# A change to a kernel

A Trainium2 kernel in Tile for eight cores. Each change is traced through the code before it is run; then its result is given, and at the end why.

## The inputs

From the reference program:

~~~python
kernel_name = 'mk_decoder_preln_d1_seqx_r8_3c7f6a'
~~~

The reference program's inputs, by name, type and shape, before any split over the cores:

~~~text
x: bfloat16 [64, 128, 128]
ctx_1024: bfloat16 [64, 77, 128]
L0_attn_Wq: bfloat16 [128, 128]
L0_attn_bq: bfloat16 [128]
L0_attn_Wk: bfloat16 [128, 128]
L0_attn_bk: bfloat16 [128]
L0_attn_Wv: bfloat16 [128, 128]
L0_attn_bv: bfloat16 [128]
L0_attn_Wo: bfloat16 [128, 128]
L0_attn_bo: bfloat16 [128]
L0_xattn_Wq: bfloat16 [16, 128, 8]
L0_xattn_bq: bfloat16 [16, 8]
L0_xattn_Wk: bfloat16 [16, 128, 8]
L0_xattn_bk: bfloat16 [16, 8]
L0_xattn_Wv: bfloat16 [16, 128, 8]
L0_xattn_bv: bfloat16 [16, 8]
L0_xattn_Wo: bfloat16 [128, 128]
L0_xattn_bo: bfloat16 [128]
L0_ffn_router_w: bfloat16 [128, 8]
L0_ffn_up_w: bfloat16 [7, 128, 512]
L0_ffn_gate_w: bfloat16 [7, 128, 512]
L0_ffn_down_w: bfloat16 [7, 512, 128]
L0_ffn_shared_up_w: bfloat16 [128, 512]
L0_ffn_shared_gate_w: bfloat16 [128, 512]
L0_ffn_shared_down_w: bfloat16 [512, 128]
~~~

## The kernel

This version passes the check below. Parts that the changes do not touch are left out, as marked.

~~~python
import numpy as np
import ml_dtypes
import concourse.bass as bass
from concourse import mybir
from concourse.libnrt import get_dma_mask_from_physical, logical_to_physical_core_id, PhysicalAddress
BF = mybir.dt.bfloat16
F32 = mybir.dt.float32
I32 = mybir.dt.int32
U16 = mybir.dt.uint16
ACT = mybir.ActivationFunctionType
OP = mybir.AluOpType
AX = mybir.AxisListType
PSUM = bass.MemoryType.PSUM
ALL = ("core_a", "core_b", "hbm")
NB, S, D, H, DH, T = 8, 128, 128, 16, 8, 77
NE, HID = 8, 512
RW = 132
NOV = 7
SCALE = DH ** -0.5
SHIFT = 32.0
BOUND2 = ((74.0 + SHIFT) / SCALE) ** 2
def input_shard_spec():
    return {"x": (ALL, None, None), "ctx_1024": (ALL, None, None)}
def _consts():
# ... lines 25 to 41 left out
    rows = [1024 * e8, 8 - e8,
            np.tile(128 * (s7 + 1), (7, 1)).ravel(),
# ... lines 44 to 47 left out
    cr = np.concatenate([np.tile(row, (128, 1)), p[:, None] + 128.0 * e8[None, :]], 1).astype(np.float32)
    ci = np.tile(np.arange(1024, dtype=np.float16), (128, 1))
    return cb, cf, cr, ci
def kernel(tc, ins, outs):
# ... lines 52 to 54 left out
    NR = cr_np.shape[1]
# ... lines 56 to 59 left out
    disp = nc.dram_tensor("disp", [NE * 1024, RW], U16)
    from contextlib import ExitStack
    with ExitStack() as es:
        cp = es.enter_context(tc.tile_pool(name="const", bufs=1))
        wk = es.enter_context(tc.tile_pool(name="work", bufs=2))
        x_sb = cp.tile([128, NB, D], BF, name="x_sb")
        xr = ins["x"][:, :, :].rearrange("b s d -> s b d")
        cb = cp.tile([128, 512], BF, name="cb")
        cf = cp.tile([128, 260], F32, name="cf")
        wq = cp.tile([128, 4, 128], BF, name="wq")
        brow = cp.tile([1, 8, 128], BF, name="brow")
        ctx_sb = cp.tile([T, NB, D], BF, name="ctx_sb")
        xw = cp.tile([128, 4, 128], BF, name="xw")
        rw = cp.tile([128, NE], BF, name="rw")
        upw = cp.tile([128, NE, HID], BF, name="upw")
        gtw = cp.tile([128, NE, HID], BF, name="gtw")
        dnw = cp.tile([128, NE, 4, D], BF, name="dnw")
        def row(eng, i, ap):
            eng.dma_start(brow[:, i], ap.rearrange("(o d) -> o d", o=1))
        crow = cp.tile([128, 2, 128], BF, name="crow")
        rrow = cp.tile([128, 4, 128], BF, name="rrow")
        nc.vector.memset(rrow[:], 0.0)
        ones256 = cp.tile([128, 256], BF, name="ones256")
# ... lines 83 to 107 left out
        cr = cp.tile([128, NR], F32, name="cr")
        nc.sync.dma_start(cr[:], cr_d[:, :])
        zz = cp.tile([128, 14 * RW], U16, name="zz")
# ... lines 111 to 120 left out
        ci = cp.tile([128, 1024], mybir.dt.float16, name="ci")
# ... lines 122 to 128 left out
        wT = cp.tile([128, 6, 128], BF, name="wT")
        bcol = cp.tile([128, 8], F32, name="bcol")
        bcb = cp.tile([128, 6], BF, name="bcb")
        x1 = cp.tile([128, NB, D], F32, name="x1")
        x2 = cp.tile([128, NB, D], F32, name="x2")
        yT = cp.tile([128, 3, NB * S], BF, name="yT")
        vm = cp.tile([128, NB, H, 9], BF, name="vm")
        kT = cp.tile([128, NB * S], BF, name="kT")
        qbd = cp.tile([128, 2, 4, NB * S], BF, name="qbd")
        ctxT = cp.tile([128, NB * T], BF, name="ctxT")
        kxT = cp.tile([128, NB * T], BF, name="kxT")
        vx = cp.tile([T, NB, H, 9], BF, name="vx")
        rls = cp.tile([128, 8, 2, H], F32, name="rls")
        warm = cp.tile([128, 128], BF, name="warm")
        nc.vector.memset(warm[:], 0.0)
        gb = cp.tile([128, 8], F32, name="gb")
        kxm = cp.tile([128, 1], F32, name="kxm")
        half = cp.tile([128, 2], F32, name="half")
        nc.gpsimd.memset(half[:], -0.5)
        eps = cp.tile([128, 1], F32, name="eps")
# ... lines 149 to 151 left out
        stage = cp.tile([128, 8, NB * D], BF, name="stage")
        with tc.tile_pool(name="pt", bufs=1, space=PSUM) as pt, tc.tile_pool(name="spool", bufs=2, space=PSUM) as spool, \
                tc.tile_pool(name="opool", bufs=1, space=PSUM) as opool, tc.tile_pool(name="fpool", bufs=1, space=PSUM) as fpool, tc.tile_pool(name="ppool", bufs=8) as ppool, tc.tile_pool(name="hp", bufs=6) as hp:
            one11 = ones256[0:1, 0:1]
            def bias_cols(ps, lo, idx):
                for i, bi in enumerate(idx):
                    nc.tensor.matmul(ps[:, lo + i:lo + i + 1], brow[:, bi], one11, start=True, stop=True)
            def wprep_qk():
                wps = pt.tile([128, 512], F32, name="wps", tag="pa")
                nc.tensor.matmul(wps[:, 0:256], wq[:, 0], rot2, start=True, stop=True)
                nc.tensor.matmul(wps[:, 256:512], wq[:, 1], rot2, start=True, stop=True)
                fill(4)
                nc.scalar.copy(wT[:, 0:2].rearrange("p a b -> p (a b)"), wps[:, 0:256])
                nc.vector.tensor_copy(wT[:, 2:4].rearrange("p a b -> p (a b)"), wps[:, 256:512])
                b_ = rrow[0:1, 2:4].rearrange("p w (h z d) -> p (w h) z d", z=2, d=4)
                r_ = rrow[0:1, 0:2].rearrange("p w (h z d) -> p (w h) z d", z=2, d=4)
                nc.gpsimd.tensor_scalar(r_[:, :, 0], b_[:, :, 1], -1.0, 1.0, op0=OP.mult, op1=OP.mult)
                nc.gpsimd.tensor_copy(r_[:, :, 1], b_[:, :, 0])
            fpt = [fpool.tile([128, 512], F32, name="fp", tag="fp")]
            wtile = fpt[0][:, 384:512]
            def fill(n):
                for i in range(n):
                    nc.tensor.matmul(wtile, warm[:], warm[:], start=True, stop=True)
            def wprep_vo():
                wps = pt.tile([128, 512], F32, name="wps2", tag="pa")
                nc.tensor.matmul(wps[:, 0:128], wq[:, 2], ident, start=True, stop=True)
                nc.tensor.matmul(wps[:, 128:256], wq[:, 3], ident, start=True, stop=True)
                nc.scalar.copy(wT[:, 4:6].rearrange("p a b -> p (a b)"), wps[:, 0:256])
            def wprep_x1():
                bps = pt.tile([128, 512], F32, name="bps2", tag="pa")
                bias_cols(bps, 0, [4, 2, 6])
                late.append(lambda: nc.scalar.copy(bcol[:, 4:5], bps[:, 0:1]))
                late.append(lambda: nc.scalar.copy(bcb[:, 4:6], bps[:, 1:3]))
            def wprep_x2():
                bps = pt.tile([128, 512], F32, name="bps3", tag="pa")
                nc.tensor.matmul(bps[0:1, 0:128], bcb[:, 4:5], wT[:, 5], start=True, stop=True)
                nc.tensor.matmul(bps[0:1, 128:256], bcb[:, 5:6], xw[:, 3], start=True, stop=True)
                late.append(lambda: nc.scalar.copy(crow[0:1].rearrange("p a b -> p (a b)"), bps[0:1, 0:256]))
            def ln_stats(src, ps, fin=True):
                n = 2 * len(ps)
                mv = wk.tile([128, 6, 2], F32, name="mv", bufs=6)
                st = wk.tile([128, 6, 6], F32, name="st", bufs=4)
                for i in range(n):
                    nc.vector.bn_stats(st[:, i], src[:, 2 * ps[0] + i])
                for i in range(n):
                    nc.vector.bn_aggr(mv[:, i], st[:, i])
                rstd = wk.tile([128, 6], F32, name="rstd", bufs=6)
                if fin:
                    ln_rstd(mv, rstd, n)
                return mv, rstd
            def ln_parts(src, p):
                mv = wk.tile([128, 6, 2], F32, name="mv", bufs=6)
                st = wk.tile([128, 6, 6], F32, name="st", bufs=4)
                rstd = wk.tile([128, 6], F32, name="rstd", bufs=6)
                nc.vector.bn_stats(st[:, 0], src[:, 2 * p])
                return [lambda: nc.vector.bn_stats(st[:, 1], src[:, 2 * p + 1]), lambda: nc.vector.bn_aggr(mv[:, 0], st[:, 0]),
                        lambda: nc.vector.bn_aggr(mv[:, 1], st[:, 1])], (mv, rstd)
            def ln_rstd(mv, rstd, n=2):
                lv = wk.tile([128, 6], F32, name="lv", bufs=4)
                nc.scalar.activation(lv[:, 0:n], mv[:, 0:n, 1], ACT.Ln, bias=eps[:])
                nc.scalar.activation(rstd[:, 0:n], lv[:, 0:n], ACT.Exp, scale=-0.5)
            def ln_rstd_pool(mv, rstd):
                ve = wk.tile([128, 2], F32, name="ve", bufs=4)
                nc.gpsimd.tensor_scalar(ve[:], mv[:, 0:2, 1], 1e-5, 1.0, op0=OP.add, op1=OP.mult)
                nc.gpsimd.tensor_tensor(rstd[:, 0:2], ve[:], half[:], op=OP.pow)
            def ln_y(src, p, mv, rstd, o, eng, y=None):
                if y is None:
                    y = wk.tile([128, 2, D], BF, name="y", bufs=4)
                if eng == "pool":
                    nm = wk.tile([128, 2], F32, name="nm", bufs=4)
                    nc.gpsimd.tensor_scalar(nm[:], mv[:, o:o + 2, 0], -1.0, 1.0, op0=OP.mult, op1=OP.mult)
                for i in range(2):
                    if eng == "pool":
                        nc.gpsimd.tensor_scalar(y[:, i], src[:, 2 * p + i], nm[:, i:i + 1], rstd[:, o + i:o + i + 1], op0=OP.add, op1=OP.mult)
                    else:
                        nc.vector.tensor_scalar(y[:, i], src[:, 2 * p + i], mv[:, o + i, 0:1], rstd[:, o + i:o + i + 1], op0=OP.subtract, op1=OP.mult)
                return y
            def ln_tp(y, eng):
                tp = pt.tile([128, 512], BF, name="tp", tag="pa" if eng == "act" else "pd")
                for i in range(2):
                    nc.tensor.transpose(tp[:, i * 128:(i + 1) * 128], y[:, i, 0:D], ident)
                return tp
            late = []
            def flush():
                for f in late:
                    f()
                del late[:]
            def ln_t(y, p, ph, eng):
                tp = ln_tp(y, eng)
                dst = yT[:, ph, p * 256:(p + 1) * 256]
                if eng == "act":
                    late.append(lambda: nc.scalar.copy(dst, tp[:, 0:256]))
                else:
                    nc.vector.tensor_copy(dst, tp[:, 0:256])
            def masks(ph, p, qr, hv, npool=0):
                for j in range(4):
                    qo = qbd[:, ph, j, p * 256:(p + 1) * 256]
                    if j < npool:
                        nc.gpsimd.tensor_scalar(qo, qr[:], hv[:, j:j + 1], 1.0, op0=OP.mult, op1=OP.mult)
                    else:
                        nc.vector.tensor_scalar(qo, qr[:], hv[:, j:j + 1], None, op0=OP.mult)
            def square(sq, src, eng):
                eng.tensor_tensor(sq, src, src, op=OP.mult)
            def guard(ph, p, qr, sq, npool=0, between=()):
                n = 2 - ph
                np_ = pt.tile([128, n, 256], F32, name="n2", tag="pd")
                nc.tensor.matmul(np_[:].rearrange("p a q -> p (a q)"), blk, sq[:, 0:n].rearrange("p a q -> p (a q)"), start=True, stop=True)
                mq = wk.tile([128, 2], F32, name="mq", bufs=3)
                nc.vector.tensor_reduce(mq[:, 0:n], np_[:], axis=AX.X, op=OP.max)
                fs = list(between)
                if fs:
                    fs.pop(0)()
                g_ = gb[:, 4 * ph + p:4 * ph + p + 1]
                nc.vector.tensor_tensor(g_, mq[:, 0:1], kxm[:] if ph else mq[:, 1:2], op=OP.mult)
                if fs:
                    fs.pop(0)()
                hv = wk.tile([128, 4], F32, name="hv", bufs=3)
                nc.vector.scalar_tensor_tensor(hv[:], g_.to_broadcast([128, 4]), BOUND2, hm, op0=OP.is_le, op1=OP.mult)
                if fs:
                    fs.pop(0)()
                masks(ph, p, qr, hv, npool)
            def proj(p, w, tag="pd"):
                ps = slice(p * 256, (p + 1) * 256)
                qp = pt.tile([128, 2, 256], F32, name="qp", tag=tag)
                for z in range(2):
                    nc.tensor.matmul(qp[:, z], rrow[:, w if z else 2 + w], ones256[:], start=True, stop=False)
                    nc.tensor.matmul(qp[:, z], wT[:, 2 * w + z], yT[:, 0, ps], start=False, stop=True)
                return qp
            def rope(p, w, qp, dst):
                tt = wk.tile([128, 2, 256], BF, name="tt", bufs=4)
                nc.vector.tensor_tensor(tt[:].rearrange("p z (b s) -> p z b s", b=2), qp[:].rearrange("p z (b s) -> p z b s", b=2),
                                        csT.unsqueeze(2).to_broadcast([128, 2, 2, 128]), op=OP.mult)
                nc.vector.tensor_tensor(dst, tt[:, 0], tt[:, 1], op=OP.add)
            def query(p):
                return wk.tile([128, 256], BF, name="qr", bufs=4), wk.tile([128, 2, 256], BF, name="sq", bufs=4)
            def keys(p):
                return kT[:, p * 256:(p + 1) * 256]
            def prep_v(p):
                vp = pt.tile([128, 2, 128], F32, name="vp", tag="pa")
                for i in range(2):
                    nc.tensor.matmul(vp[:, i], yT[:, 0, (2 * p + i) * 128:(2 * p + i + 1) * 128], wT[:, 4], start=True, stop=True)
                late.append(lambda: nc.scalar.copy(vm[:, 2 * p:2 * p + 2, :, 0:8].rearrange("p b h d -> p (b h) d"), vp[:].rearrange("p b (h d) -> p (b h) d", h=H)))
            def xproj(p, qr):
                qp = pt.tile([128, 256], F32, name="xqp", tag="pd")
                nc.tensor.matmul(qp[:], xw[:, 0], yT[:, 1, p * 256:(p + 1) * 256], start=True, stop=True)
                nc.vector.tensor_scalar(qr[:], qp[:], bcol[:, 4:5], None, op0=OP.add)
            def ctx_s():
                prep["sqk"] = wk.tile([128, NB * T], BF, name="sqk", bufs=1)
                prep["mk"] = wk.tile([128, 2], F32, name="mk", bufs=1)
                square(prep["sqk"][:], kxT[:], nc.vector)
            def ctx_n(g):
                np_ = pt.tile([128, 512], F32, name="n2k", tag="pd")
                nc.tensor.matmul(np_[:, 0:4 * T], blk, prep["sqk"][:, g * 4 * T:(g + 1) * 4 * T], start=True, stop=True)
                mk = prep["mk"]
                nc.vector.tensor_reduce(mk[:, g:g + 1], np_[:, 0:4 * T], axis=AX.X, op=OP.max)
                if g == 1:
                    nc.vector.tensor_tensor(kxm[:], mk[:, 0:1], mk[:, 1:2], op=OP.max)
            def ctx_t():
                tp = pt.tile([128, 640], BF, name="ctp", tag="pa")
                for b in range(NB):
                    nc.tensor.transpose(tp[:, b * 80:b * 80 + T], ctx_sb[:, b], ident[0:T, 0:T])
                late.append(lambda: nc.scalar.copy(ctxT[:].rearrange("p (b t) -> p b t", b=8), tp[:].rearrange("p (b t) -> p b t", b=8)[:, :, 0:T]))
            def ctx_k(g):
                n4 = 4 * T
                kp = pt.tile([128, 512], F32, name="ckp", tag="pa")
                if g == 0:
                    bias_cols(kp, 400, [5])
                nc.tensor.matmul(kp[:, 0:n4], xw[:, 1], ctxT[:, g * n4:(g + 1) * n4], start=True, stop=True)
                if g == 0:
                    late.append(lambda: nc.scalar.copy(bcol[:, 5:6], kp[:, 400:401]))
                late.append(lambda: nc.scalar.activation(kxT[:, g * n4:(g + 1) * n4], kp[:, 0:n4], ACT.Identity, bias=bcol[:, 5:6]))
            def ctx_v(g):
                vp = pt.tile([128, 4, 128], F32, name="cvp", tag="pa")
                for b in range(4):
                    nc.tensor.matmul(vp[0:T, b], ctxT[:, (4 * g + b) * T:(4 * g + b + 1) * T], xw[:, 2], start=True, stop=True)
                late.append(lambda: nc.scalar.copy(vx[:, 4 * g:4 * g + 4, :, 0:8].rearrange("p b h d -> p (b h) d"), vp[0:T].rearrange("p b (h d) -> p (b h) d", h=H)))
            cfg = [(kT, vm, 128, x_sb, x1), (kxT, vx, T, x1, x2)]
            pbs, sps, fps = {}, {}, {}
            def score(t, k):
                ph, p = divmod(t, 4)
                kt, nk = cfg[ph][0], cfg[ph][2]
                b = 2 * p + k // 2
                sp = sps[t, k] = spool.tile([128, 2, 4, 128], F32, name="sp", tag="sp")
                for gg in range(2):
                    g = 2 * (k % 2) + gg
                    nc.tensor.matmul(sp[0:nk, gg], kt[32 * g:32 * g + 32, b * nk:(b + 1) * nk],
                                     qbd[32 * g:32 * g + 32, ph, :, b * 128:(b + 1) * 128], start=True, stop=True)
            def expo(t, k):
                ph, p = divmod(t, 4)
                nk = cfg[ph][2]
                if k % 2 == 0:
                    pbs[t, k // 2] = ppool.tile([128, H, 128], BF, name="pb")
                sp = sps.pop((t, k))
                pq = pbs[t, k // 2][0:nk, 8 * (k % 2):8 * (k % 2) + 8]
                nc.scalar.activation(pq.rearrange("p h q -> p (h q)"), sp[0:nk].rearrange("p a h q -> p (a h q)"), ACT.Exp, scale=SCALE, bias=-SHIFT)
                if ph == 0:
                    nc.gpsimd.affine_select(pq, pq, pattern=[[0, 8], [1, 128]], compare_op=OP.is_ge, fill=0.0, base=0, channel_multiplier=-1)
            def av(t, bi):
                ph, p = divmod(t, 4)
                vt, nk = cfg[ph][1:3]
                if bi == 0:
                    fps[t, 0] = opool.tile([128, 2, H, 9], F32, name="ol", tag="ol")
                pb = pbs.pop((t, bi))
                for h in range(H):
                    nc.tensor.matmul(fps[t, 0][:, bi, h], pb[0:nk, h], vt[:, 2 * p + bi, h], start=True, stop=True)
            def norm(t):
                ol = fps.pop((t, 0))
                rl = rls[:, t]
                nc.vector.reciprocal(rl, ol[:, :, :, 8])
                on = fps[t, 1] = wk.tile([128, 2, H, 8], BF, name="on", bufs=3)
                nc.vector.tensor_tensor(on[:], ol[:, :, :, 0:8], rl.unsqueeze(3).to_broadcast([128, 2, H, 8]), op=OP.mult)
            def otr(t, act=False):
                on = fps.pop((t, 1))
                fp = fps[t, 2] = fpt[0]
                tp = fp[:, 0:128].bitcast(BF)
                for bi in range(2):
                    nc.tensor.transpose(tp[:, bi * 128:(bi + 1) * 128], on[:, bi].rearrange("p h d -> p (h d)"), ident)
                oT = fps[t, 3] = wk.tile([128, 256], BF, name="oT", bufs=3)
                (nc.scalar.copy if act else nc.vector.tensor_copy)(oT[:], tp[:, 0:256])
            def wout(t):
                ph, p = divmod(t, 4)
                fp, oT = fps.pop((t, 2)), fps.pop((t, 3))
                wo = wT[:, 5] if ph == 0 else xw[:, 3]
                res, dst = cfg[ph][3:]
                yp = fp[:, 128:384].rearrange("p (b d) -> p b d", b=2)
                for bi in range(2):
                    nc.tensor.matmul(yp[:, bi], ones_r, crow[:, ph], start=True, stop=False)
                    nc.tensor.matmul(yp[:, bi], oT[:, bi * 128:(bi + 1) * 128], wo, start=False, stop=True)
                nc.vector.tensor_tensor(dst[:, 2 * p:2 * p + 2], yp, res[:, 2 * p:2 * p + 2], op=OP.add)
            oh = cp.tile([128, NB, NE], BF, name="oh")
            yext = []
            for p in range(4):
                ye_ = cp.tile([128, 2, RW], BF, name=f"yext{p}")
                yext.append(ye_)
            scat = []
            def router(p, tag="pd"):
                lp = pt.tile([128, 2, 2, NE], F32, name="lp", tag=tag)
                mx, m2, sm, pr = [wk.tile([128, 2], F32, name=n) for n in ("mx", "m2", "sm", "pr")]
                lm, ex, rr, ps = [wk.tile([128, 2, NE], F32, name=n) for n in ("lm", "ex", "rr", "ps")]
                sl = wk.tile([128, 2], I32, name="sl")
                ohp = oh[:, 2 * p:2 * p + 2]
                pos = lp[:, 1]
                wide = lambda v: v[:].unsqueeze(2).to_broadcast([128, 2, NE])
                def r0():
                    for i in range(2):
                        b = 2 * p + i
                        nc.tensor.matmul(lp[:, 0, i], yT[:, 2, b * 128:(b + 1) * 128], rw[:], start=True, stop=True)
                    nc.vector.tensor_reduce(mx[:], lp[:, 0], axis=AX.X, op=OP.max)
                def r1():
                    nc.vector.tensor_tensor(lm[:], lp[:, 0], wide(mx), op=OP.subtract)
                    nc.scalar.activation(ex[:], lm[:], ACT.Exp)
                def r2():
                    nc.vector.scalar_tensor_tensor(rr[:], lm[:], 0.0, c_ramp.unsqueeze(1).to_broadcast([128, 2, NE]), op0=OP.is_ge, op1=OP.mult)
                def r3():
                    nc.vector.tensor_reduce(m2[:], rr[:], axis=AX.X, op=OP.max)
                def r4():
                    nc.vector.tensor_tensor(ohp, rr[:], wide(m2), op=OP.is_equal)
                    nc.tensor.matmul(pos.rearrange("p i e -> p (i e)"), tri, ohp.rearrange("p i e -> p (i e)"), start=True, stop=False, skip_group_check=True)
                    for j in range(2 * p):
                        nc.tensor.matmul(pos, ones_r, oh[:, j:j + 1].to_broadcast([128, 2, NE]), start=False, stop=False, skip_group_check=True)
                    nc.tensor.matmul(pos[:, 1], ones_r, oh[:, 2 * p], start=False, stop=True, skip_group_check=True)
                def e3():
                    nc.vector.tensor_reduce(sm[:], ex[:], axis=AX.X, op=OP.add)
                def e4():
                    nc.vector.reciprocal(pr[:], sm[:])
                def e5():
                    nc.vector.tensor_single_scalar(yext[p][:].bitcast(F32)[:, :, 64], pr[:], 2.0, op=OP.mult)
                def p0():
                    nc.vector.tensor_tensor(ps[:], pos, c_reg.unsqueeze(1).to_broadcast([128, 2, NE]), op=OP.add)
                def p1():
                    nc.vector.tensor_tensor(ps[:], ps[:], ohp, op=OP.mult)
                def p2():
                    with nc.allow_low_precision("row indices below 8192 are exact"):
                        nc.vector.tensor_reduce(sl[:], ps[:], axis=AX.X, op=OP.add)
                def sc():
                    for i in range(2):
                        ins_ = nc.gpsimd.indirect_dma_start(out=disp[:, :], out_offset=bass.IndirectOffsetOnAxis(ap=sl[:, i:i + 1], axis=0),
                                                            in_=yext[p][:, i].bitcast(U16), in_offset=None)
                        for prev in scat:
                            tc.declare_no_dep(ins_.ins, prev.ins, reason="the rows of distinct tokens are distinct")
                        scat.append(ins_)
                return [r0, r1, r2, r3, r4, e3, p0, e4, p1, e5, p2, sc]
            def run(fs):
                for f in fs:
                    f()
            hs = {}
            def hidden_mm(g, c):
                gs = slice(g * 512, (g + 1) * 512)
                gu = spool.tile([128, 2, 512], F32, name="gu", tag="sp")
                nc.tensor.matmul(gu[:, 0], gtw[:, 7, c * 128:(c + 1) * 128], yT[:, 2, gs], start=True, stop=True)
                nc.tensor.matmul(gu[:, 1], upw[:, 7, c * 128:(c + 1) * 128], yT[:, 2, gs], start=True, stop=True)
                sg = hp.tile([128, 512], BF, name="sg")
                nc.scalar.activation(sg[:], gu[:, 0], ACT.Silu)
                hs[g, c] = gu, sg
            def hidden_hd(g, c):
                gu, sg = hs[g, c]
                hd = hs[g, c] = hp.tile([128, 512], BF, name="hd", bufs=10)
                nc.vector.tensor_tensor(hd[:], gu[:, 1], sg[:], op=OP.mult)
            def residual(q):
                xb = hs[q] = hp.tile([128, 2, 128], BF, name="xb", bufs=4)
                nc.gpsimd.tensor_copy(xb[:], x2[:, 2 * q:2 * q + 2])
            def down(g):
                a = hs["acc", g] = fpool.tile([128, 4, 128], F32, name="acc1", tag="fp") if g else opool.tile([128, 4, 128], F32, name="acc0", tag="ol")
                for i in range(4):
                    o = 256 * (i // 2) + i % 2
                    for c in range(4):
                        nc.tensor.matmul(a[:, i], hs[g, c][:, o:o + 255:2], dnw[:, 7, c], start=(c == 0 and i == 0), stop=False, skip_group_check=True)
                for q in (2 * g, 2 * g + 1):
                    for bi in range(2):
                        for j in range(2):
                            nc.tensor.matmul(a[64 * bi:64 * bi + 64, (q % 2) * 2 + j], ident[:, j:128:2], hs[q][:, bi], start=False, stop=False, skip_group_check=True)
            def check():
                rf = rls[:].rearrange("p t b h -> p (t b h)")
                ok = cp.tile([128, 264], BF, name="ok")
                okp = cp.tile([128, 1], BF, name="okp")
                def c0():
                    nc.vector.tensor_single_scalar(ok[:, 256:264], gb[:], BOUND2, op=OP.is_le)
                    nc.vector.tensor_single_scalar(ok[:, 0:256], rf, 1e-36, op=OP.is_ge)
                def c1():
                    nc.vector.scalar_tensor_tensor(ok[:, 0:256], rf, 1e30, ok[:, 0:256], op0=OP.is_le, op1=OP.mult)
                def c2():
                    nc.vector.tensor_reduce(okp[:], ok[:], axis=AX.X, op=OP.min)
                def c3():
                    okn = pt.tile([1, 1], F32, name="okn", tag="pd")
                    nc.tensor.matmul(okn[:], okp[:], ones256[:, 0:1], start=True, stop=True)
                    nc.vector.tensor_copy(flag[:], okn[:])
                return [c0, c1, c2, c3]
            flag = cp.tile([1, 1], I32, name="flag")
            def plan(between=()):
                fs = list(between)
                def gap():
                    if fs:
                        fs.pop(0)()
                tot = pt.tile([128, NE], F32, name="tot", tag="pd")
                for i in range(NB):
                    nc.tensor.matmul(tot[:], ones_r, oh[:, i], start=(i == 0), stop=(i == NB - 1))
                sc = wk.tile([1, 8, 64], F32, name="sc", bufs=1)
                NT = sc[:, 1, 0:7]
                nc.vector.tensor_tensor(sc[:, 0, 0:49].rearrange("o (e k) -> o e k", k=7), tot[0:1, 0:7].unsqueeze(2).to_broadcast([1, 7, 7]),
                                        c_thr[0:1].rearrange("o (e k) -> o e k", k=7), op=OP.is_gt)
                nc.vector.tensor_reduce(NT, sc[:, 0, 0:49].rearrange("o (e k) -> o e k", k=7), axis=AX.X, op=OP.add)
                gap()
                nc.vector.tensor_tensor(sc[:, 2, 0:42].rearrange("o (e f) -> o e f", f=7), NT.unsqueeze(1).to_broadcast([1, 6, 7]),
                                        c_le[0:1].rearrange("o (e f) -> o e f", f=7), op=OP.mult)
                nc.vector.tensor_reduce(sc[:, 3, 0:6], sc[:, 2, 0:42].rearrange("o (e f) -> o e f", f=7), axis=AX.X, op=OP.add)
                gap()
                ind = sc[:, 4, 0:42].rearrange("o (s e) -> o s e", e=6)
                nc.vector.tensor_tensor(ind, sc[:, 3, 0:6].unsqueeze(1).to_broadcast([1, 7, 6]), c_s[0:1].rearrange("o (s e) -> o s e", e=6), op=OP.is_le)
                nc.vector.tensor_reduce(sc[:, 5, 0:7], ind, axis=AX.X, op=OP.add)
                gap()
                nc.vector.tensor_tensor(sc[:, 6, 0:42].rearrange("o (s e) -> o s e", e=6), ind, NT[:, 0:6].unsqueeze(1).to_broadcast([1, 7, 6]), op=OP.mult)
                nc.vector.tensor_reduce(sc[:, 7, 0:7], sc[:, 6, 0:42].rearrange("o (s e) -> o s e", e=6), axis=AX.X, op=OP.add)
                gap()
                dyn = wk.tile([1, 2, 8], I32, name="dyn", bufs=1)
                nc.vector.tensor_single_scalar(dyn[:, 0, 0:7], sc[:, 5, 0:7], 512.0, op=OP.mult)
                nc.vector.scalar_tensor_tensor(sc[:, 7, 8:15], sc[:, 7, 0:7], -128.0, c_row[0:1], op0=OP.mult, op1=OP.add)
                nc.vector.scalar_tensor_tensor(dyn[:, 1, 0:7], sc[:, 5, 0:7], 1024.0, sc[:, 7, 8:15], op0=OP.mult, op1=OP.add)
                while fs:
                    gap()
                return dyn
            def slow_scores(t, bi):
                ph, p = divmod(t, 4)
                kt, nk = cfg[ph][0], cfg[ph][2]
                b = 2 * p + bi
                pb = pbs[t, bi] = ppool.tile([128, H, 128], BF, name="pb")
                for g in range(4):
                    sp = spool.tile([128, 2, 4, 128], F32, name="sp", tag="sp")
                    for j in range(4):
                        nc.tensor.matmul(sp[:, 0, j, 0:nk], qbd[32 * g:32 * g + 32, ph, j, b * 128:(b + 1) * 128],
                                         kt[32 * g:32 * g + 32, b * nk:(b + 1) * nk], start=True, stop=True)
                    ss = wk.tile([128, 4, 128], F32, name="ss")
                    nc.vector.tensor_copy(ss[:, :, 0:nk], sp[:, 0, :, 0:nk])
                    if ph == 0:
                        nc.gpsimd.affine_select(ss[:], ss[:], pattern=[[0, 4], [-1, 128]], compare_op=OP.is_ge, fill=-3.0e38, base=0, channel_multiplier=1)
                    smx = wk.tile([128, 4], F32, name="smx")
                    nc.vector.tensor_reduce(smx[:], ss[:, :, 0:nk], axis=AX.X, op=OP.max)
                    nc.vector.tensor_tensor(ss[:, :, 0:nk], ss[:, :, 0:nk], smx[:].unsqueeze(2).to_broadcast([128, 4, nk]), op=OP.subtract)
                    pn = wk.tile([128, 4, 128], BF, name="pn")
                    nc.scalar.activation(pn[:, :, 0:nk], ss[:, :, 0:nk], ACT.Exp, scale=SCALE)
                    tq = spool.tile([128, 2, 4, 128], F32, name="sp", tag="sp")
# ... lines 532 to 535 left out
            def slow():
                for i in range(4):
                    nc.sync.dma_start(disp[i * 1792:(i + 1) * 1792, :].rearrange("(p j) c -> p (j c)", p=128), zz[:])
                del scat[:]
                hs.clear()
                fpt[0] = fpool.tile([128, 512], F32, name="fp", tag="fp")
                for t in range(8):
                    ph, p = divmod(t, 4)
                    qr, _ = query(p)
                    if ph == 0:
                        rope(p, 0, proj(p, 0), qr[:])
                    else:
                        mv, rs = ln_stats(x1, [p])
                        ln_t(ln_y(x1, p, mv, rs, 0, "dve"), p, 1, "dve")
# ... lines 550 to 557 left out
                for p in range(4):
                    mv, rs = ln_stats(x2, [p])
                    ln_y(x2, p, mv, rs, 0, "dve", yext[p][:, :, 0:D])
                    ln_t(yext[p], p, 2, "dve")
                    run(router(p))
            E_ = mybir.EngineType
            with tc.manual_schedule(engines={E_.PE, E_.Activation, E_.DVE, E_.Pool}):
                lnx, prep, ys = {}, {}, {}
                def prep_q(p, act=False):
                    qp = proj(p, 0)
                    prep[p] = qr, sq = query(p)
                    if act:
                        nc.scalar.square(sq[:, 0], qp[:, 0])
                    rope(p, 0, qp, qr[:])
                    if not act:
                        square(sq[:, 0], qr[:], nc.vector)
                def prep_k(p, act=False):
                    kp = proj(p, 1, "pa" if act else "pd")
                    if act:
                        nc.scalar.square(prep[p][1][:, 1], kp[:, 0])
                    rope(p, 1, kp, keys(p))
                    if not act:
                        square(prep[p][1][:, 1], keys(p), nc.vector)
                fill(26)
                mv0, rs0 = ln_stats(x_sb, [0])
                wprep_qk()
# ... lines 584 to 586 left out
                mv3, rs3 = ln_stats(x_sb, [1, 2, 3])
                fill(4)
                prep_q(0, True)
                prep_k(0, True)
# ... lines 591 to 600 left out
                FILL = [2, 2, 2, 2, 0, 0, 0, 0]
                side = {(0, 0): lambda: ln_t(ys.pop(2), 2, 0, "act"), (0, 1): lambda: prep_v(1), (0, 2): lambda: ln_t(ys.pop(3), 3, 0, "act"),
                        (0, 3): wprep_x1, (1, 0): wprep_x2, (1, 1): ctx_t, (1, 2): lambda: ctx_k(0), (1, 3): lambda: ctx_k(1),
                        (2, 0): lambda: prep_v(2), (2, 2): lambda: ctx_v(0), (2, 3): lambda: ctx_v(1), (3, 0): lambda: prep_v(3)}
                prepare = {(0, 0): lambda: prep_k(1), (0, 1): lambda: guard(0, 1, *prep[1]), (0, 2): lambda: prep_q(2), (0, 3): lambda: prep_k(2),
                           (1, 0): lambda: guard(0, 2, *prep[2]), (1, 2): lambda: prep_q(3), (1, 3): lambda: prep_k(3), (2, 0): lambda: guard(0, 3, *prep[3]),
                           (2, 1): ctx_s, (2, 2): lambda: ctx_n(0), (2, 3): lambda: ctx_n(1)}
                def beat(t, k):
                    expo(t, k)
                    flush()
                    if (t, k) != (7, 3):
                        score(*divmod(4 * t + k + 1, 4))
                def extra(t, k):
                    for d in (side, prepare):
                        if (t, k) in d:
                            d[t, k]()
                for t in range(8):
# ... lines 618 to 622 left out
                    if t >= 2:
                        wout(t - 2)
                        src, q = (x1, t - 2) if t < 6 else (x2, t - 6)
                        if t < 3 or t == 7:
                            lnx[t - 2] = ln_stats(src, [q], False)
                        else:
                            between, lnx[t - 2] = ln_parts(src, q)
                    extra(t, 0)
                    beat(t, 1)
                    if 3 <= t < 7:
                        guard(1, t - 3, *prep[t + 1], between=between)
                    if t > 0:
                        av(t - 1, 0)
                    extra(t, 1)
                    if t == 7:
                        r0 = router(0)
                        run(r0[0:2])
                    fill(FILL[t])
                    beat(t, 2)
                    if t >= 2:
                        (ln_rstd if t < 5 or t == 7 else ln_rstd_pool)(*lnx[t - 2])
                        ys[t - 2] = ln_y(src, q, lnx[t - 2][0], lnx[t - 2][1], 0, "pool",
                                         yext[q][:, :, 0:D] if t >= 6 else None)
                    if t == 7:
                        run(r0[2:])
                    if t > 0:
                        av(t - 1, 1)
                        norm(t - 1)
                    extra(t, 2)
                    fill(FILL[t])
                    beat(t, 3)
                    if t > 0:
                        otr(t - 1)
                    if 2 <= t < 7:
                        ln_t(ys.pop(t - 2), q, 1 if t < 6 else 2, "dve")
                    extra(t, 3)
                    if t >= 4:
# ... lines 660 to 670 left out
                l2 = ln_stats(x2, [2], False)
                r1 = router(1)
                run(r1[0:4])
                wout(7)
                ln_rstd(*l2)
                ln_y(x2, 2, *l2, 0, "pool", yext[2][:, :, 0:D])
                run(r1[4:7])
                l3 = ln_stats(x2, [3], False)
                run(r1[7:])
                ln_t(yext[2], 2, 2, "act")
                flush()
                ln_rstd(*l3)
                ln_y(x2, 3, *l3, 0, "dve", yext[3][:, :, 0:D])
                ln_t(yext[3], 3, 2, "act")
                r2 = router(2)
                run(r2[0:1])
                flush()
                run(r2[1:5])
                r3 = router(3, "pa")
                run(r3[0:1])
                for a, b in zip(r2[5:], r3[1:]):
                    run([b, a])
                nc.scalar.preload_act_table_set("silu_and_others")
                for c in (0, 1):
                    hidden_mm(0, c)
                fill(12)
                run(r3[len(r2) - 4:])
                for q in range(4):
                    residual(q)
                for c in (0, 1):
                    hidden_hd(0, c)
                def both(g, c):
                    hidden_mm(g, c)
                    hidden_hd(g, c)
                dyn = plan([lambda g=g, c=c: both(g, c) for g, c in ((0, 2), (0, 3), (1, 0), (1, 1), (1, 2))] + [lambda: down(0), lambda: both(1, 3)])
            fin = cp.tile([128, NB, D], BF, name="fin")
            ye = cp.tile([128, 14, RW], U16, name="ye")
            yet = cp.tile([128, 14, 128], BF, name="yet")
            def experts(dyn, aside=()):
                aside = list(aside)
                nc.sync.dma_start(ye[:, 0:7], disp[0:7168, :].rearrange("(e r p) c -> r p e c", e=7, p=128)[0])
                _, ex_off = nc.values_load_multi_w_load_instructions(dyn[0:1, 0, 0:7], engines=[mybir.EngineType.PE], min_val=0, max_val=6 * 512)
                for k, (eng, et) in enumerate([(nc.sync, mybir.EngineType.SP), (nc.scalar, mybir.EngineType.Activation)]):
                    lo, hi = [(0, 7), (7, 7)][k]
                    if lo == hi:
                        continue
                    _, rb = nc.values_load_multi_w_load_instructions(dyn[0:1, 1, lo:hi], engines=[et], min_val=0, max_val=7040)
                    for s_ in range(lo, hi):
                        eng.dma_start(ye[:, 7 + s_], disp[bass.ds(rb[s_ - lo], 128), :])
                gw, uw, dw = [w[:].rearrange(r) for w, r in ((gtw, "p e h -> p (e h)"), (upw, "p e h -> p (e h)"), (dnw, "p e c d -> p (e c d)"))]
                tiles = {}
                def slots(lo, hi):
                    tp = pt.tile([128, 512], BF, name="tpe", tag="pa")
                    for s_ in range(lo, hi):
                        nc.tensor.transpose(tp[:, (s_ - lo) * 128:(s_ - lo + 1) * 128], ye[:, s_].bitcast(BF)[:, 0:128], ident)
                    nc.scalar.copy(yet[:, lo:hi].rearrange("p s q -> p (s q)"), tp[:, 0:(hi - lo) * 128])
                def weights(s_):
                    if s_ < 7:
                        return lambda m, c: m[:, s_ * 512 + c * 128:s_ * 512 + (c + 1) * 128]
                    return lambda m, c: m[:, bass.ds(ex_off[s_ - 7] + c * 128, 128)]
                def tile_hidden(s_):
                    w = weights(s_)
                    pm = hp.tile([128, 1024], BF, name="pm", bufs=5)
                    nc.vector.tensor_scalar(pm[:], ci[:], ye[:, s_].bitcast(F32)[:, 65:66], None, op0=OP.is_equal)
                    gu = spool.tile([128, 2, 512], F32, name="gu", tag="sp")
                    for c in range(4):
                        nc.tensor.matmul(gu[:, 0, c * 128:(c + 1) * 128], w(gw, c), yet[:, s_], start=True, stop=True)
                    for c in range(4):
                        nc.tensor.matmul(gu[:, 1, c * 128:(c + 1) * 128], w(uw, c), yet[:, s_], start=True, stop=True)
                    sg = hp.tile([128, 512], BF, name="sg")
                    nc.scalar.activation(sg[:], gu[:, 0], ACT.Silu)
                    hd = hp.tile([128, 512], BF, name="hd", bufs=10)
                    nc.vector.tensor_tensor(hd[:], gu[:, 1], sg[:], op=OP.mult)
                    tiles[s_] = [w, pm, hd]
                def tile_down(s_):
                    w, pm, hd = tiles[s_]
                    rp = pt.tile([128, 512], F32, name="rp", tag=("pd", "pa")[s_ % 2])
                    for c in range(4):
                        nc.tensor.matmul(rp[:, 0:128], hd[:, c * 128:(c + 1) * 128], w(dw, c), start=(c == 0), stop=(c == 3))
                    rs_ = hp.tile([128, 128], BF, name="rs")
                    nc.scalar.activation(rs_[:], rp[:, 0:128], ACT.Copy, scale=ye[:, s_].bitcast(F32)[:, 64:65])
                    tiles[s_].append(rs_)
                def combine(s_):
                    _, pm, _, rs_ = tiles.pop(s_)
                    for i in range(NB):
                        o = 256 * (i // 2) + i % 2
                        nc.tensor.matmul(hs["acc", i // 4][:, i % 4], pm[:, o:o + 255:2], rs_[:], start=False, stop=(s_ == 13), skip_group_check=True)
                with tc.manual_schedule(engines={E_.PE, E_.Activation, E_.DVE, E_.Pool}):
                    for g in range(2):
                        for c in range(4):
                            if (g, c) not in hs:
                                hidden_mm(g, c)
                                hidden_hd(g, c)
                        for q in (2 * g, 2 * g + 1):
                            if q not in hs:
                                residual(q)
                        if ("acc", g) not in hs:
                            down(g)
                    slots(0, 4)
                    slots(4, 7)
                    for s_ in range(14 + 3):
                        if s_ < 14:
                            tile_hidden(s_)
                        if 0 <= s_ - 2 < 14:
                            tile_down(s_ - 2)
                        if s_ >= 7 and aside:
                            aside.pop(0)()
                        if s_ in (4, 5):
                            slots(*((7, 11), (11, 14))[s_ - 4])
                        if s_ >= 3:
                            combine(s_ - 3)
                    for g in range(2):
                        nc.scalar.copy(fin[:, g * 4:(g + 1) * 4], hs["acc", g][:])
            experts(dyn, check())
            good = nc.values_load(flag[0:1, 0:1], min_val=0, max_val=128)
            with tc.If(good < 128, preferred_fallthrough_block=False):
                slow()
                dyn = plan()
                experts(dyn)
        ov = out[:, :, :].rearrange("(r b) s d -> r (b s d)", r=8).rearrange("r (a q f) -> q r a f", a=4, q=128)
        finv = fin[:].rearrange("p (a j) d -> p a (j d)", j=2)
        stv = stage[:].rearrange("p r (a f) -> p r a f", a=4)
        with tc.collective(replica_groups=[list(range(8))], shared_outs=[stage[:]], sems=2) as cc:
            for g in range(2):
                for arm in tc.SwitchCoreId([mybir.EngineType.Pool], n=128):
# ... lines 796 to 799 left out
                    if rank == 0:
                        tot = 0
                        for r in range(1, 8):
                            src = logical_to_physical_core_id(base + r, arm.node_id_4)
                            tot += bin(get_dma_mask_from_physical(src, tgt)).count("1")
                        if g == 0:
                            cc.wait_entry_barrier(synchronizes=[stage[:]])
                        cc.wait_inc(cc.sems[g], tot, acquire=[sg_])
                    else:
                        ta = PhysicalAddress.from_phys(tgt)
                        cc.remote_dma(sg_[:, rank], finv[:, 2 * g:2 * g + 2], remote_sem=cc.sems[g], pid=ta.pnc, routing_id=ta.rid,
# ... lines 811 to 815 left out
~~~

## The check

Each version is built for the chip and then run in the instruction-level simulator with its race detector on. The run must end, and the outputs must be finite and agree with the reference within bounds. A version can fail by a data race, a semaphore race, a deadlock, NaN or inf, wrong values, a read of memory that it has not written, or a refusal by the build. The simulator fills memory that was never written with NaN and refuses most reads of bytes that still belong to an earlier tile. Tile gives a tile its slot at its first write; tiles of one tag take their slots in the order in which the code first writes them, while other ready work may be reordered; a deadlock over slots is found when the kernel is built.

## Change 1, to the kernel above

~~~diff
--- before.py
+++ after.py
@@ -437,16 +437,20 @@
             hs = {}
             def hidden_mm(g, c):
                 gs = slice(g * 512, (g + 1) * 512)
-                gu = spool.tile([128, 2, 512], F32, name="gu", tag="sp")
-                nc.tensor.matmul(gu[:, 0], gtw[:, 7, c * 128:(c + 1) * 128], yT[:, 2, gs], start=True, stop=True)
-                nc.tensor.matmul(gu[:, 1], upw[:, 7, c * 128:(c + 1) * 128], yT[:, 2, gs], start=True, stop=True)
+                if (4 * g + c) % 3 == 2:
+                    gp, up = [pt.tile([128, 512], F32, name="gu_" + t_, tag=t_) for t_ in ("pa", "pd")]
+                else:
+                    gu = spool.tile([128, 2, 512], F32, name="gu", tag="sp")
+                    gp, up = gu[:, 0], gu[:, 1]
+                nc.tensor.matmul(gp[:, 0:512], gtw[:, 7, c * 128:(c + 1) * 128], yT[:, 2, gs], start=True, stop=True)
+                nc.tensor.matmul(up[:, 0:512], upw[:, 7, c * 128:(c + 1) * 128], yT[:, 2, gs], start=True, stop=True)
                 sg = hp.tile([128, 512], BF, name="sg")
-                nc.scalar.activation(sg[:], gu[:, 0], ACT.Silu)
-                hs[g, c] = gu, sg
+                nc.scalar.activation(sg[:], gp[:, 0:512], ACT.Silu)
+                hs[g, c] = up, sg
             def hidden_hd(g, c):
-                gu, sg = hs[g, c]
-                hd = hs[g, c] = hp.tile([128, 512], BF, name="hd", bufs=10)
-                nc.vector.tensor_tensor(hd[:], gu[:, 1], sg[:], op=OP.mult)
+                up, sg = hs[g, c]
+                hd = hs[g, c] = hp.tile([128, 512], BF, name="hd", bufs=14)
+                nc.vector.tensor_tensor(hd[:], up[:, 0:512], sg[:], op=OP.mult)
             def residual(q):
                 xb = hs[q] = hp.tile([128, 2, 128], BF, name="xb", bufs=4)
                 nc.gpsimd.tensor_copy(xb[:], x2[:, 2 * q:2 * q + 2])
@@ -477,12 +481,12 @@
                     nc.vector.tensor_copy(flag[:], okn[:])
                 return [c0, c1, c2, c3]
             flag = cp.tile([1, 1], I32, name="flag")
-            def plan(between=()):
+            def plan(between=(), tag="pd"):
                 fs = list(between)
                 def gap():
                     if fs:
                         fs.pop(0)()
-                tot = pt.tile([128, NE], F32, name="tot", tag="pd")
+                tot = pt.tile([128, NE], F32, name="tot", tag=tag)
                 for i in range(NB):
                     nc.tensor.matmul(tot[:], ones_r, oh[:, i], start=(i == 0), stop=(i == NB - 1))
                 sc = wk.tile([1, 8, 64], F32, name="sc", bufs=1)
@@ -680,29 +684,32 @@
                 ln_t(yext[2], 2, 2, "act")
                 flush()
                 ln_rstd(*l3)
+                r2 = router(2)
+                run(r2[0:2])
                 ln_y(x2, 3, *l3, 0, "dve", yext[3][:, :, 0:D])
+                run(r2[2:4])
                 ln_t(yext[3], 3, 2, "act")
-                r2 = router(2)
-                run(r2[0:1])
                 flush()
-                run(r2[1:5])
+                run(r2[4:7])
                 r3 = router(3, "pa")
                 run(r3[0:1])
-                for a, b in zip(r2[5:], r3[1:]):
+                for a, b in zip(r2[7:], r3[1:]):
                     run([b, a])
                 nc.scalar.preload_act_table_set("silu_and_others")
+                fill(6)
                 for c in (0, 1):
                     hidden_mm(0, c)
-                fill(12)
-                run(r3[len(r2) - 4:])
+                run(r3[len(r2) - 6:])
                 for q in range(4):
                     residual(q)
-                for c in (0, 1):
-                    hidden_hd(0, c)
-                def both(g, c):
-                    hidden_mm(g, c)
-                    hidden_hd(g, c)
-                dyn = plan([lambda g=g, c=c: both(g, c) for g, c in ((0, 2), (0, 3), (1, 0), (1, 1), (1, 2))] + [lambda: down(0), lambda: both(1, 3)])
+                order = [(g, c) for g in range(2) for c in range(4)]
+                def piece(k):
+                    if k + 2 < 8:
+                        hidden_mm(*order[k + 2])
+                    hidden_hd(*order[k])
+                piece(0)
+                piece(1)
+                dyn = plan([lambda k=k: piece(k) for k in range(2, 8)])
             fin = cp.tile([128, NB, D], BF, name="fin")
             ye = cp.tile([128, 14, RW], U16, name="ye")
             yet = cp.tile([128, 14, 128], BF, name="yet")
@@ -739,7 +746,7 @@
                         nc.tensor.matmul(gu[:, 1, c * 128:(c + 1) * 128], w(uw, c), yet[:, s_], start=True, stop=True)
                     sg = hp.tile([128, 512], BF, name="sg")
                     nc.scalar.activation(sg[:], gu[:, 0], ACT.Silu)
-                    hd = hp.tile([128, 512], BF, name="hd", bufs=10)
+                    hd = hp.tile([128, 512], BF, name="hd", bufs=14)
                     nc.vector.tensor_tensor(hd[:], gu[:, 1], sg[:], op=OP.mult)
                     tiles[s_] = [w, pm, hd]
                 def tile_down(s_):
@@ -764,13 +771,13 @@
                         for q in (2 * g, 2 * g + 1):
                             if q not in hs:
                                 residual(q)
-                        if ("acc", g) not in hs:
-                            down(g)
                     slots(0, 4)
                     slots(4, 7)
                     for s_ in range(14 + 3):
                         if s_ < 14:
                             tile_hidden(s_)
+                        if s_ < 2:
+                            down(s_)
                         if 0 <= s_ - 2 < 14:
                             tile_down(s_ - 2)
                         if s_ >= 7 and aside:
~~~

### Trace

1. Hunks in order.
 (a) `hidden_mm`: when `(4 * g + c) % 3 == 2`, the two products go to two `pt` tiles, tags "pa" and "pd" (one bank each). Otherwise they go to one `spool` tile (tag "sp", two banks). `hs[g, c]` now holds `up, sg`.
 (b) `hidden_hd`: reads `up[:, 0:512]`; `hd` gets `bufs=14`.
 (c) `plan` gains `tag="pd"`, used for `tot`.
 (d) `router(2)` is started before `ln_y(x2, 3, ...)`; its slices and those of `router(3, "pa")` change; `fill(12)` becomes `fill(6)`, earlier.
 (e) `both` is replaced by `piece(k)`, with hidden products two ahead; `piece(0)` and `piece(1)` precede `plan`.
 (f) `hd` in `tile_hidden` gets `bufs=14`.
 (g) `down` moves into the slot loop of `experts`, at `s_` 0 and 1.

2. PSUM space. `pt` holds tags "pa" and "pd" with bufs=1, two banks. `spool` holds [128,2,4,128] F32, 4 KiB, times 2, four banks. `opool` and `fpool` hold one each. The sum is 8 banks, and the new tiles at [128,512] F32 are exactly 2 KiB each, so nothing grows.

3. Shapes and engines in (a) and (b). `gp[:, 0:512]` is either a full `pt` tile or `gu[:, 0]`, which is [128,512]; the matmul output is 512 fp32 in one bank. ScalarE reads `gp` from PSUM. VectorE multiplies `up` (PSUM) by `sg` (SBUF), so one tensor input only comes from PSUM, as the Trainium skill's PSUM page requires. Legal.

4. Router slices in (d). The list is [r0, r1, r2, r3, r4, e3, p0, e4, p1, e5, p2, sc], 12 entries. For `r2`: 0:2, 2:4, 4:7, then `r2[7:]` is 5 entries, so all 12 run once. For `r3`: 0:1, then the zip takes entries 1 to 5. The remainder starts at `len(r2) - 6` = 6. Complete. Does r3's `r4` (pair 4) read `oh` columns 0 to 6 before they exist? r2's `r4` ran in `run(r2[4:7])`, so columns 4 and 5 are written; column 6 is written by r3's `r4` itself just before its matmuls.

5. Is `yT` of pair 2 ready for `r2[0:2]`? `ln_t(yext[2], 2, 2, "act")` queues the copy and the `flush()` before `ln_rstd(*l3)` issues it. Yes. `lp` of router 2 takes "pd" after router 1 finished with `run(r1[7:])`. `lp` of router 3 takes "pa" after the second `flush()` has copied the transposes out. Both first writes have their releasing readers earlier in the code.

6. The pipeline in (e). `order` = (0,0),(0,1),(0,2),(0,3),(1,0),(1,1),(1,2),(1,3), indices 0 to 7. The condition holds for indices 2 and 5.
 First: hidden products 0 and 1 take both "sp" slots. `run(r3[6:])` begins with `p0`, the last reader of r3's `lp`, so "pa" comes free.
 `piece(0)`: `hidden_mm(*order[2])` = (0,2), 2 % 3 = 2, so `gp` takes "pa" and `up` takes "pd". Then `hidden_hd` of index 0 frees one "sp" slot.
 `piece(1)`: index 3 takes that "sp" slot; then `hidden_hd` of index 1.
 At this point `up` of index 2 lies in the only "pd" slot, and its only reader, `hidden_hd` of index 2, belongs to `piece(2)`, not yet issued.

7. Next comes `dyn = plan([lambda k=k: piece(k) for k in range(2, 8)])`. No tag is passed, so the default "pd" applies: `tot = pt.tile([128, NE], F32, name="tot", tag=tag)`. The first of the matmuls into `tot` is its first write and must take the "pd" slot. That slot has bufs=1 and belongs to `up` of (0,2). So `tot` waits for the release of `up`, which depends on the VectorE multiply `nc.vector.tensor_tensor(hd[:], up[:, 0:512], sg[:], op=OP.mult)` for (0,2).

8. Where is that multiply in VectorE's order? In `plan`, VectorE first gets the `is_gt` `tensor_tensor`, which reads `tot[0:1, 0:7]`, then the reduce into `NT`, and only then `gap()`, which pops `piece(2)`: `hidden_mm` of index 4, then `hidden_hd` of index 2. All of this stands under `tc.manual_schedule(engines={E_.PE, E_.Activation, E_.DVE, E_.Pool})`, which names the Vector engine, so its instructions keep the written order. Hence: the multiply of (0,2) sits behind the `is_gt` instruction; that one needs the `tot` matmuls; these need the "pd" slot; the slot needs the multiply. A closed cycle.

9. Could anything open it? Letting the multiply overtake would need VectorE reordering, which the manual schedule excludes, and the Trainium skill's VectorE queue is strict FIFO on the chip. A second "pd" slot does not exist, since `pt` has bufs=1. Could `tot` be first written before `up`? The matmuls of (0,2) precede it in code and on the PE, and tiles of a tag are first written in code order. Would "pa" differ? `gp` is read only by the Silu activation, issued before `plan`; but "pa" is not what the call selects. In the old code, `both` finished each multiply at once, its tiles were in "sp", and "pd" was free at `tot`.

10. Remaining pieces, were the cycle absent. Index 4 (`piece(2)`) takes the "sp" slot freed by index 1; index 5 (`piece(3)`) takes "pa" and "pd" after index 2's multiply and `tot`'s reader; index 6 (`piece(4)`) follows index 3's release in `piece(3)`; index 7 follows index 4's. No second cycle there.

11. (f) and (g): `down(0)` runs after `tile_hidden(0)`, `down(1)` after `tile_hidden(1)`. At most 8 + 2 `hd` tiles are live before the first release, within 14. `combine(0)` comes at `s_` = 3, after both accumulators exist, and `tile_down(0)` at `s_` = 2. `acc1` in "fp" follows the last `fill` and `wout(7)`. In the slow path `plan()` has no pieces, and `experts` calls each `hidden_mm` and `hidden_hd` adjacently, so "pd" is released before its next use. Slow's own body is partly left out and is not needed.

12. Weighing. The only fault found is the "pd" cycle between `tot` and the multiply of (0,2). It does not depend on data or timing, since the order is fixed on PE and VectorE, and it concerns slots, so it should appear while the kernel is built. The forecast is a deadlock, reported at build.

Verdict before the run: it deadlocks (chance of passing: 4 in 100).

### Result

The version deadlocked.

~~~text
concourse.bass_interp.DeadlockException: Deadlock detected!
Tile tot_1449 (needed by I-1450, InstMatmult from kernel.py::491) is waiting for a slot of tag 'pd' of pool 'pt' (bufs=1); all of that tag's slots are held by gu_pd_1435.
If the tiles on a line above must be live at the same time, raise bufs= for their tag or give some of them another tag.
Core 0, ins I-1451, InstMatmult from kernel.py::491 deadlocked waiting for instruction I-1450, InstMatmult from kernel.py::491 to start in instruction I-1451
Core 0, ins I-1452, InstMatmult from kernel.py::491 deadlocked waiting for instruction I-1451, InstMatmult from kernel.py::491 to start in instruction I-1452
Core 0, ins I-1459, InstTensorTensor from kernel.py::494 deadlocked waiting for instruction I-1457, InstMatmult from kernel.py::491 to complete in instruction I-1459
Core 0, ins I-1460, InstTensorReduce from kernel.py::496 deadlocked waiting for instruction I-1459, InstTensorTensor from kernel.py::494 to complete in instruction I-1460
Core 0, ins I-1462, InstMatmult from kernel.py::445 deadlocked waiting for instruction I-1457, InstMatmult 
~~~

## Trying a fix

Steps 7 and 8 found this fault: `tot_1449` needs "pd" for I-1450, `gu_pd_1435` is `up` of (0,2), and I-1459 is the `is_gt` instruction ahead of its multiply. One repair is a slot whose last reader precedes `plan`; the existing `tag` parameter can select "pa". The message is cut after I-1462.

~~~diff
--- before.py
+++ after.py
@@ -710,5 +710,5 @@
                 piece(0)
                 piece(1)
-                dyn = plan([lambda k=k: piece(k) for k in range(2, 8)])
+                dyn = plan([lambda k=k: piece(k) for k in range(2, 8)], "pa")
             fin = cp.tile([128, NB, D], BF, name="fin")
             ye = cp.tile([128, 14, RW], U16, name="ye")
~~~

The "pa" slot belongs to `gp` of (0,2), read only by a Silu issued in `piece(0)`. Index 5 takes "pa" after the `is_gt` read of `tot`, and "pd" after the multiply in `piece(2)`. PSUM stays at eight banks. The slow path keeps "pd", where nothing is pending. The remaining risk is a hidden second fault: the larger `hd` ring adds 4 KiB per partition, and `down` has moved. Both look sound. Chance of passing: 88 in 100.

The patched version passed the check.

The run confirms that the build finds no slot deadlock and that the version passes the check in the simulator; it was not run on a chip. The patch cures the fault and keeps the two-ahead pipeline, the moved `down` calls and every other hunk. Its price is that the `tot` matmuls wait for the Silu that reads `gp` of (0,2). No hunk was tested alone, and no other printed place needs mending.

## Why change 1 failed

The rule comes from the message and the code: a tile waits until its tag's slot is released, and the wait can never end when the release stands behind a dependent of the waiting tile in a fixed engine order.

The old kernel kept all hidden products in tag "sp", with the multiplies of (0,0) and (0,1) issued before `plan` and each later one in the same gap as its products, so "pd" was free for `tot`.

On a chip. The build stops while the instructions are being ordered, so no program exists and nothing reaches a chip.

The trace in hindsight. The forecast was right, by the true cause, which steps 6 to 8 found. Step 9 already set "pa" apart, since the only reader of `gp` is issued before `plan`; the patched version bears that out.

Step 4 calls the tiles of `router(3)` "pair 4", where the code has p = 3, and its "columns 0 to 6" leaves out column 7, which the `tri` matmul reads and the same `r4` writes just before; its conclusion stands.

Step 10's finding of no second cycle is not shown by the failing run; the patched version, which issues the pieces in the same order, builds. The slow path rests partly on left-out lines, as the trace says.

To carry over. When a software pipeline moves a tile into a tag that other code also allocates, find which tile must wait while all slots of that tag are held. Then check that no access that must release its slot stands, in a manually ordered engine's queue or through its data, behind anything that depends on the waiting tile.
